# A change to a kernel

A Trainium2 kernel in raw Bass. Each change is traced through the code before it is run; then its result is given, and at the end why.

## The inputs

From the reference program:

~~~python
kernel_name = 'mk_seq_postln_d2_jaxref_r8_7caa44'
~~~

The reference program's inputs, by name, type and shape:

~~~text
L0_attn_x: float32 [4, 512, 128]
L0_attn_W_qkv: float32 [128, 384]
L0_attn_b_qkv: float32 [384]
L0_attn_W_out: float32 [128, 128]
L0_attn_b_out: float32 [128]
L0_ffn_w_gate: float32 [16, 128]
L0_ffn_w1_e: float32 [16, 64, 128]
L0_ffn_w3_e: float32 [16, 64, 128]
L0_ffn_w2_e: float32 [16, 128, 64]
L0_ffn_w1_s: float32 [128, 128]
L0_ffn_w3_s: float32 [128, 128]
L0_ffn_w2_s: float32 [128, 128]
L1_attn_Wq: float32 [128, 128]
L1_attn_bq: float32 [128]
L1_attn_Wk: float32 [128, 128]
L1_attn_bk: float32 [128]
L1_attn_Wv: float32 [128, 128]
L1_attn_bv: float32 [128]
L1_attn_Wo: float32 [128, 128]
L1_attn_bo: float32 [128]
L1_attn_random_matrix: float32 [8, 32]
L1_ffn_W: float32 [128, 128]
L1_ffn_b: float32 [128]
L1_ffn_R: float32 [8, 128]
L1_ffn_A: float32 [8, 16, 128]
L1_ffn_B: float32 [8, 128, 16]
~~~

## The kernel

This version passes the check below. Parts that the changes do not touch are left out, as marked.

~~~python
from contextlib import ExitStack
import numpy as np
import concourse.bass as bass
from concourse import mybir
P = 128
F32 = mybir.dt.float32
BF16 = mybir.dt.bfloat16
ALU = mybir.AluOpType
ACT = mybir.ActivationFunctionType
X = mybir.AxisListType.X
NB, T, D = 4, 512, 128
NT = T // P
H, DH = 16, 8
HG = 4
NG = H // HG
GROUPS = NB * NG
KROW = 96
AHEAD = 2 * HG * NT + 4
E0, F0, EP = 16, 64, 8
E1, R1 = 8, 16
# ... lines 21 to 28 left out
def columns(widths):
    at, out = 0, {}
# ... lines 31 to 34 left out
EARLY_AT, EARLY_N = columns(EARLY)
LATE_AT, LATE_N = columns(LATE)
def program(nc, x_in, xT_in, early_in, late_in, sel_in, identb_in, parts_dram, out):
    with ExitStack() as ctx:
        def sb(name, shape, dt=F32):
            return ctx.enter_context(nc.sbuf_tensor(name, shape, dt))
        def sem(name):
            return ctx.enter_context(nc.semaphore(name))
        early = sb("early", [P, EARLY_N])
        late = sb("late", [P, LATE_N])
        c_ = {k: early[:, a:b] for k, (a, b) in EARLY_AT.items()}
# ... lines 46 to 48 left out
        sel = sb("sel", [3 * E0, EP, P], BF16)
        xT = sb("xT", [P, NB * T])
# ... lines 51 to 64 left out
        attnT = sb("attnT", [P, T])
# ... lines 66 to 71 left out
        rt = sb("rt", [P, 24, NT * E0])
# ... lines 73 to 79 left out
        gate_s = A0[:, 0:2 * T].rearrange("p (i t) -> p i t", t=T)
        prod = A0[:, 2 * T:4 * T].rearrange("p (i t) -> p i t", t=T)
        hid = A0[:, 4 * T:7 * T].rearrange("p (i t) -> p i t", t=T)
        eq_ = B0[:, 0:2 * T].rearrange("p (i t) -> p i t", t=T)
        ek_ = B0[:, 2 * T:4 * T].rearrange("p (i t) -> p i t", t=T)
        gh = B0[:, 6 * T:7 * T].rearrange("p (n d) -> p n d", n=NT)
        ghT = B0[:, 7 * T:8 * T]
        QF = A1.rearrange("p (i c t) -> p i c t", i=2, c=NT)
        KF = B1[:, 0:4 * T].rearrange("p (n f) -> p n f", n=NT)
        outb = B1[:, 4 * T:8 * T].rearrange("p (n d) -> p n d", d=D)
        wqR, wkR, bias_row = (probs[:, 0, i, :] for i in range(3))
        bias_parts = probs[0:1, 1, 0:3, :].rearrange("p i t -> p (i t)").bitcast(BF16)\
# ... lines 92 to 97 stand in the diff
            sem(n) for n in ("x_ld", "res_ld", "rope_ld", "table_ld", "early_ld", "late_ld", "init_pool", "init_dve"))
        sm_full, sm_free, s_full, exp_done, pv_done, o_evac = (
            sem(n) for n in ("sm_full", "sm_free", "s_full", "exp_done", "pv_done", "o_evac"))
        ps_full = [sem(f"ps_full{i}") for i in range(8)]
        rot0_done, rot_done, v_done, maxT_done, maxp_done = (
            sem(n) for n in ("rot0_done", "rot_done", "v_done", "maxT_done", "maxp_done"))
        split_done = [sem(f"split_done{i}") for i in range(2)]
        parts_st = [sem(f"parts_st{i}") for i in range(2)]
# ... lines 106 to 124 stand in the diff
        last = NB - 1
        ropes = [("rope", b, m) for b in range(2) for m in range(4)]
        slots = [[] for _ in range(HALVES)]
        for b in range(NB):
# ... lines 129 to 140 left out
            if b:
                for i, at in enumerate((1, 3, 5, 9)):
                    slots[w + at].append(("heads", b - 1, i))
                for kind, at in (("attnT", 12), ("proj", 15), ("norm", 24), ("resT", 26)):
# ... lines 145 to 169 stand in the diff
            uses[i % 2].append(("gate_e", i, 0))
            uses[2 + i % 2].append(("up_e", i, 0))
# ... lines 172 to 184 stand in the diff
            if kind == "up_e":
                n, p = divmod(b, PAIRS)
                return (hid_done, b + 1) if p == EP else (prod_done, n * EP + p + 1)
# ... lines 188 to 199 stand in the diff
        def bank_of(u):
            return ps[turn[u][0]]
        def wait_free(eng, u):
            bank, n = turn[u]
            if n:
                eng.wait_ge(*read_out(uses[bank][n - 1]))
        def wait_full(eng, u):
            bank, n = turn[u]
            eng.wait_ge(ps_full[bank], n + 1 - sum(v[0] == "y_e" for v in uses[bank][:n]))
# ... lines 209 to 214 left out
        def _(sp):
            sp.dma_start(xT[:, 0:T], xT_in[:, 0:T]).then_inc(rope_ld, 16)
# ... lines 217 to 219 left out
            sp.dma_start(xT[:, T:2 * T], xT_in[:, T:2 * T]).then_inc(x_ld, 16)
# ... lines 221 to 224 left out
            def load_stacks(b, h0, h1, done):
                for i in range(2):
# ... lines 227 to 231 left out
                    if i == 0:
                        sp.dma_start(dst[0:9 * DH, :], src.rearrange("p d n -> (p d) n").unsqueeze(0)
                                     .to_broadcast([3, 3 * DH, n])).then_inc(done, 16)
                    else:
                        for p in range(3):
                            sp.dma_start(dst[p * 3 * DH:(p + 1) * 3 * DH, :], src[p].unsqueeze(0)
                                         .to_broadcast([3, DH, n])).then_inc(done, 16)
# ... lines 239 to 252 left out
            sp.dma_start(xT[:, 2 * T:], xT_in[:, 2 * T:]).then_inc(x_ld, 16)
# ... lines 254 to 256 left out
            for w in range(HALVES):
# ... lines 258 to 268 left out
                if w == 7:
                    sp.dma_start(late[:, :], late_in).then_inc(late_ld, 16)
                    sp.dma_start(sel[:, :, :], sel_in).then_inc(late_ld, 16)
# ... lines 272 to 275 left out
            for b in range(NB):
                sp.wait_ge(res_done[3], b + 1)
                sp.dma_start(out[b * T:(b + 1) * T, :].rearrange("(n p) d -> p n d", p=P),
                             outb[:, b * NT:(b + 1) * NT, :]).then_inc(stored, 16)
            sp.wait_ge(stored, 16 * NB)
        @block.gpsimd
        def _(pool):
            n = [0]
            def link(ins):
                n[0] += 1
                ins.then_inc(pool_chain, 1)
                pool.wait_ge(pool_chain, n[0])
            def tt(o, a, b, op):
                return nc.gpsimd.tensor_tensor(out=o, in0=a, in1=b, op=op)
            def rope_split(b, i):
# ... lines 291 to 296 left out
                nc.gpsimd.tensor_scalar(parts[:, i, 0, :], v, 1.0, None, ALU.mult).then_inc(split_done[i], 1)
            def rest_split(b, i):
# ... lines 299 to 301 left out
                nc.gpsimd.tensor_scalar(parts[:, i, 1, :], v, 1.0, None, ALU.mult).then_inc(split_done[i], 1)
                pool.wait_ge(split_done[i], 3 * b + 2)
                tt(parts[:, i, 2, :], v, parts[:, i, 1, :], ALU.subtract).then_inc(split_done[i], 1)
            def deviation(k, b):
# ... lines 306 to 314 stand in the diff
                if kind == "split":
                    rest_split(a, m)
                if kind == "norm":
                    deviation(0, a)
                if kind == "norm1":
                    deviation(1, a)
                if kind == "norm2":
                    deviation(2, a)
# ... lines 323 to 333 stand in the diff
            link(nc.gpsimd.memset(wide(QS[1], 64, KROW), 0.0))
            link(nc.gpsimd.memset(wide(KS[1], 64, KROW), 0.0))
            nc.gpsimd.memset(wide(KS[1], KROW, P), TWO_ONES).then_inc(init_pool, 1)
# ... lines 337 to 349 left out
            for w in range(HALVES):
                for s in slots[w]:
                    beside_pool(*s)
                if w == 7:
# ... lines 354 to 360 stand in the diff
        @block.tensor
        def _(pe):
            mm = nc.tensor.matmul
# ... lines 364 to 393 left out
            def values(n, half):
# ... lines 395 to 397 left out
                if half == 0:
# ... lines 399 to 402 left out
                    if kt == 0 and G:
                        pe.wait_ge(o_evac, G)
# ... lines 405 to 411 left out
            def beside_pe(kind, b, m):
# ... lines 413 to 420 left out
                if kind == "heads" and m == 0:
                    pe.wait_ge(o_evac, NG * (b + 1))
                if kind == "attnT":
                    pe.wait_ge(attn_done, NT * (b + 1))
                if kind == "AT":
                    pe.wait_ge(attn_done, NB * NT + 2 * (b + 1))
                if kind == "proj":
                    pe.wait_ge(attnT_done, b + 1)
                    if b == 0:
                        pe.wait_ge(late_ld, 48)
                if kind == "Y1":
                    pe.wait_ge(attnT_done, NB + b + 1)
                if kind in ("resT", "x2T", "x3T"):
                    pe.wait_ge(res_done[("resT", "x2T", "x3T").index(kind)], b + 1)
                if kind == "gate":
                    pe.wait_ge(resT_done, b + 1)
# ... lines 437 to 443 stand in the diff
                    pe.wait_ge(kf_done, 4 * (b + 1))
                    pe.wait_ge(v36_done, b + 1)
                if kind == "O" and m == 0:
# ... lines 447 to 453 stand in the diff
                    pe.wait_ge(ghT_done, b + 1)
                wait_free(pe, u)
                if kind == "rope":
# ... lines 457 to 540 left out
            for n in range(HALVES // 2):
# ... lines 542 to 557 left out
                for s in slots[2 * n + 1]:
                    beside_pe(*s)
            def down(i):
                b, p = divmod(i, PAIRS)
# ... lines 562 to 569 stand in the diff
                    last_ = mm(bank_of(u)[:, t * D:(t + 1) * D], hid[:, i % 3, t * P:(t + 1) * P], w2,
                               start=(p == 0 and t == 0), stop=(p == EP and t == NT - 1), skip_group_check=True)
                last_.then_inc(down_done, 1)
            pe.wait_ge(exp_done, HALVES)
            pe.wait_ge(sm_free, GROUPS * HG * NT)
            for i in range(NB * PAIRS):
                b, p = divmod(i, PAIRS)
                for kind, w, ws in (("gate_e", "w1", "w1s"), ("up_e", "w3", "w3s")):
# ... lines 578 to 580 left out
                    mm(bank_of(u)[:, :], wt, xT[:, b * T:(b + 1) * T], start=True, stop=True).then_inc(fullness(u), 1)
                if p < EP:
# ... lines 583 to 586 left out
                    mm(bank_of(u)[:, :], sel[:, p, :], cT[:, b, :], start=True, stop=True).then_inc(fullness(u), 1)
# ... lines 588 to 595 left out
        def _(act):
            fn = nc.scalar.activation
            def exps(w):
# ... lines 599 to 602 left out
                fn(probs[:, n % 2, 2 * hf:2 * hf + 2, :], psum[:, 2 * hf:2 * hf + 2, :], ACT.Exp,
                   scale=float(DH) ** -0.5).then_inc(exp_done, 1)
            def outputs(G):
                b = G // NG
                act.wait_ge(pv_done, NT * (G + 1))
                if b >= 2 and G % NG == 0:
                    wait_full(act, ("heads", b - 2, 3))
                fn(OU[:, b % 2, G % NG, :], ps[6][:, :], ACT.Copy).then_inc(o_evac, 1)
            def beside_act(kind, a, m):
                u = (kind, a, m)
                if kind == "rope" and a:
                    wait_full(act, u)
                    act.wait_ge(split_done[m // 2], 3 * a)
                    fn(rot[:, m, :], bank_of(u)[:, :], ACT.Identity, bias=c_["b_rope"][:, m:m + 1]).then_inc(rot_done, 1)
                if kind in ("attnT", "AT"):
                    wait_full(act, u)
                    if kind == "AT" and a:
                        wait_full(act, ("Y1", a - 1, 0))
                    if kind == "AT" and not a:
                        wait_full(act, ("proj", last, 0))
                    if kind == "attnT" and a:
                        wait_full(act, ("proj", a - 1, 0))
                    fn(attnT[:, :], bank_of(u)[:, :], ACT.Copy).then_inc(attnT_done, 1)
                if kind in ("resT", "x2T", "x3T"):
# ... lines 627 to 633 stand in the diff
                        act.wait_ge(cparts_done, a)
                    fn(rt[:, 0, :], bank_of(u)[:, 0:NT * E0], ACT.Exp, scale=-1.0).then_inc(expneg_done, 1)
                if kind == "combine":
                    wait_full(act, u)
                    fn(cT[:, a, :], bank_of(u)[0:3 * E0, :], ACT.Copy).then_inc(cT_done, 1)
                if kind == "wR":
                    wait_full(act, u)
                    fn((wqR, wkR)[m][:, :], bank_of(u)[:, :], ACT.Copy).then_inc(wr_done, 1)
                if kind == "K":
# ... lines 643 to 646 left out
                    fn(ek_[:, i % 2, :], bank_of(u)[:, :], ACT.Exp, bias=minus1[:, 0:1]).then_inc(expk_done, 1)
                if kind == "Q":
                    i = 4 * a + m
                    wait_full(act, u)
                    if i >= 2:
                        act.wait_ge(qf_done, i - 1)
# ... lines 653 to 659 stand in the diff
                        wait_full(act, ("Y2", a - 1, 0))
                    fn(ghT[:, :], bank_of(u)[:, :], ACT.Copy).then_inc(ghT_done, 1)
            act.wait_ge(init_dve, 1)
            fn(rt[:, 23, 0:1], minus1[:, 0:1], ACT.Exp)
# ... lines 664 to 667 left out
            for n in range(HALVES // 2):
# ... lines 669 to 676 left out
                for s in slots[2 * n + 1]:
                    beside_act(*s)
            for i in range(NB * PAIRS):
                u = ("gate_e", i, 0)
# ... lines 681 to 687 stand in the diff
                beside_act(*s)
        @block.vector
        def _(dve):
            V = nc.vector
            n = [0]
            def link(ins):
                n[0] += 1
                ins.then_inc(dve_chain, 1)
                dve.wait_ge(dve_chain, n[0])
            def after(ins):
                n[0] += 1
                at = n[0]
# ... lines 700 to 730 stand in the diff
                dve.wait_ge(sum_done[k], b + 1)
                for t in range(NT):
                    ins = V.bn_stats(stats[:, t, :], z[:, b % 2, t, :])
                    if t < NT - 1:
                        yield
                yield from after(ins)
                for t in range(NT):
                    ins = V.bn_aggr(mv[:, b, t, :], stats[:, t, :])
                ins.then_inc(stat_done[k], 1)
                yield
            def normalise(k, b):
                dve.wait_ge(rstd_done[k], b + 1)
                target = outb if k == 3 else res
                for t in range(NT):
                    ins = V.tensor_scalar(target[:, b * NT + t, :], z[:, b % 2, t, :], mv[:, b, t, 0:1],
                                          rstd[:, b, t:t + 1], ALU.subtract, ALU.mult)
# ... lines 747 to 759 stand in the diff
                yield from after(tt(eq, eq, le, ALU.mult))
                yield from after(tt(gt, gt, eq, ALU.add))
            def route(a):
                dve.wait_ge(expneg_done, a + 1)
                s = r3(1, E0)
                yield from after(V.tensor_scalar(rt[:, 0, :], rt[:, 0, :], 1.0, None, ALU.add))
                yield from after(V.reciprocal(rt[:, 1, :], rt[:, 0, :]))
                sg = rt[:, 1, :].rearrange("p (g e) -> p g e", e=4)
                pr = rt[:, 2:4, :].rearrange("p a n -> p (a n)")[:, 0:96].rearrange("p (g e) -> p g e", e=6)
                tt(pr[:, :, 0:3], sg[:, :, 0:3], sg[:, :, 1:4], ALU.add)
                tt(pr[:, :, 3:5], sg[:, :, 0:2], sg[:, :, 2:4], ALU.add)
                gs = r3(4, 8)
                V.memset(gs[:, :, 4:8], -1.0)
                yield from after(tt(pr[:, :, 5:6], sg[:, :, 0:1], sg[:, :, 3:4], ALU.add))
                yield from after(V.tensor_reduce(out=gs[:, :, 0:4], in_=pr.rearrange("p (t g) e -> p t g e", g=4), axis=X,
                                                 op=ALU.max))
                m8 = r3(5, 8)
# ... lines 777 to 783 stand in the diff
                mk = rt[:, 12, :].rearrange("p (t g e) -> p t g e", g=4, e=4)
                s44 = rt[:, 1, :].rearrange("p (t g e) -> p t g e", g=4, e=4)
                yield from after(tt(mk, s44, allow.unsqueeze(3).to_broadcast([P, NT, 4, 4]), ALU.mult))
                yield from after(tt(mk, mk, am1.unsqueeze(3).to_broadcast([P, NT, 4, 4]), ALU.add))
                masked = r3(12, E0)
# ... lines 789 to 795 stand in the diff
                yield from after(V.reduce_sum(tot, w, X))
                yield from after(V.tensor_scalar(tot, tot, 1e-6, None, ALU.add))
                yield from after(V.reciprocal(tot, tot))
                yield from after(tt(w, w, tot.unsqueeze(2).to_broadcast([P, NT, E0]), ALU.mult))
                if a:
                    wait_full(dve, ("combine", a - 1, 0))
                yield from after(V.tensor_copy(cparts[:, :, 0:E0], w))
                yield from after(tt(w, w, cparts[:, :, 0:E0], ALU.subtract))
                yield from after(V.tensor_copy(cparts[:, :, E0:2 * E0], w))
                tt(cparts[:, :, 2 * E0:], w, cparts[:, :, E0:2 * E0], ALU.subtract).then_inc(cparts_done, 1)
# ... lines 806 to 837 stand in the diff
                dve.wait_ge(sm_full, u + 1)
                if i == 0 and G >= 4:
# ... lines 840 to 842 left out
            def split_max(G):
                u = ("max", G, 0)
                wait_full(dve, u)
                if G >= 2:
                    dve.wait_ge(maxrow_ld[G % 2], 48 * (G // 2))
                    dve.wait_ge(maxp_done, G - 1)
                v = maxT[:, G % 2, :]
                o = maxp[:, G % 2, :, :]
                m = bank_of(u)[0:HG * NT, 0:P]
                yield from after(V.tensor_copy(o[:, 0, :], m))
                tt(v, m, o[:, 0, :], ALU.subtract).then_inc(maxT_done, 1)
                yield
                dve.wait_ge(maxT_done, G + 1)
                yield from after(V.tensor_copy(o[:, 1, :], v))
                tt(o[:, 2, :], v, o[:, 1, :], ALU.subtract).then_inc(maxp_done, 1)
                yield
# ... lines 859 to 865 stand in the diff
                        dve.wait_ge(table_ld, 16)
                    V.scalar_tensor_tensor(out=rot[:, m, :], in0=bank_of(u)[:, :], scalar=c_["b_rope"][:, m:m + 1],
                                           in1=c_["cos"] if m % 2 == 0 else c_["sin"],
                                           op0=ALU.add, op1=ALU.mult).then_inc(rot0_done, 1)
                    if m % 2:
# ... lines 871 to 879 left out
                        tt(parts[:, i, 2, :], v, parts[:, i, 1, :], ALU.subtract).then_inc(split_done[i], 1)
                if kind == "val":
# ... lines 882 to 884 left out
                    tt(VA[a % 2][:, :, :, 0:DH], bank_of(u)[:, :].rearrange("p (t h d) -> p t h d", t=NT, d=DH),
                       c_["bv_row"].rearrange("p (h d) -> p h d", d=DH).unsqueeze(1).to_broadcast([P, NT, H, DH]),
                       ALU.add).then_inc(v_done, 1)
                if kind == "heads":
                    wait_full(dve, u)
                    if a >= 2 and m == 0:
                        wait_full(dve, ("attnT", a - 2, 0))
                    v = bank_of(u)[:, :].rearrange("p (h c) -> p h c", c=32)
                    link(V.reciprocal(rden[:, m, :], v[:, :, DH]))
                    tt(attn[:, a % 2, m, :].rearrange("p (h d) -> p h d", d=DH), v[:, :, 0:DH],
                       rden[:, m, :].unsqueeze(2).to_broadcast([P, H, DH]), ALU.mult).then_inc(attn_done, 1)
                if kind in ("proj", "Y1", "Y2"):
# ... lines 897 to 913 stand in the diff
                        dve.wait_ge(kb_done, m)
                    V.tensor_scalar(bias_row[:, :], bank_of(u)[:, :], 1.0, None, ALU.add).then_inc(row_done, 1)
# ... lines 916 to 920 left out
                    tt(o[:, 2, :], v, o[:, 1, :], ALU.subtract).then_inc(kb_done, 1)
                if kind == "K":
                    i = 4 * a + m
                    dve.wait_ge(expk_done, i + 1)
                    if a and m == 0:
                        wait_full(dve, ("KV", a - 1, 0))
# ... lines 927 to 929 left out
                if kind == "V":
                    wait_full(dve, u)
                    if a:
                        wait_full(dve, ("KV", a - 1, 0))
                    tt(V36[:, :, :, 0:HG * DH], bank_of(u)[:, :].rearrange("p (t c d) -> p t c d", t=NT, c=NG),
                       c_["bv1_row"].rearrange("p (c d) -> p c d", c=NG).unsqueeze(1).to_broadcast([P, NT, NG, HG * DH]),
                       ALU.add).then_inc(v36_done, 1)
                    step(3)
                if kind == "Q":
                    i = 4 * a + m
                    dve.wait_ge(expq_done, i + 1)
                    if a >= 2 and m == 0:
                        wait_full(dve, ("O", a - 2, 1))
# ... lines 943 to 945 left out
                if kind == "KV":
                    wait_full(dve, u)
                    if a:
                        wait_full(dve, ("O", a - 1, 1))
                    tt(KVB[:, :, :], bank_of(u)[:, 0:4 * KVW].rearrange("p (c k) -> p c k", k=KVW),
                       c_["mask"].unsqueeze(1).to_broadcast([P, NG, KVW]), ALU.mult).then_inc(kvb_done, 1)
                    step(8)
                if kind == "O":
                    wait_full(dve, u)
                    if m == 0 and a >= 2:
                        wait_full(dve, ("AT", a - 2, 0))
# ... lines 957 to 960 left out
                    for t in range(2):
                        ins = tt(attn[:, a % 2, 2 * m + t, :].rearrange("p (c h d) -> p c h d", h=HG, d=DH),
                                 v[:, 4 * t:4 * t + 4, 0:32].rearrange("p c (h d) -> p c h d", d=DH),
                                 rt[:, 21, 16 * t:16 * t + 16].rearrange("p (c h) -> p c h", h=HG).unsqueeze(3)
                                 .to_broadcast([P, NG, HG, DH]), ALU.mult)
                    ins.then_inc(attn_done, 1)
                    step(8)
# ... lines 968 to 977 stand in the diff
                beside_dve(*s)
            dve.wait_ge(early_ld, 16)
            beside_dve("val", 0, 0)
# ... lines 981 to 986 left out
            for w in range(HALVES):
                for i in range(2):
                    if AHEAD + 2 * w + i < GROUPS * HG * NT:
                        reduce_scores(AHEAD + 2 * w + i)
# ... lines 991 to 1017 stand in the diff
def rows(v):
    return np.broadcast_to(np.asarray(v)[None, :], (P, v.shape[0]))
def kernel(**inputs):
# ... lines 1021 to 1047 left out
    def reset(e):
# ... lines 1049 to 1052 left out
    late = dict(w_out=a["L0_attn_W_out"], bout_row=rows(a["L0_attn_b_out"]), wg=a["L0_ffn_w_gate"].T,
# ... lines 1054 to 1056 left out
                bq_rep=np.broadcast_to(a["L1_attn_bq"][:, None], (D, P)), bk_rep=np.broadcast_to(a["L1_attn_bk"][:, None], (D, P)),
                bv1_row=rows(a["L1_attn_bv"]), bo1_row=rows(a["L1_attn_bo"]), mask=mask,
                lr=a["L1_ffn_R"].T, la=a["L1_ffn_A"].reshape(E1 * R1, D).T, lw=a["L1_ffn_W"].T,
# ... lines 1060 to 1066 stand in the diff
        "in_early": np.ascontiguousarray(np.concatenate([early[k] for k in EARLY], 1)),
        "in_late": np.ascontiguousarray(np.concatenate([late[k] for k in LATE], 1)),
        "in_sel": sel.reshape(3 * E0, EP, P).astype(bf), "in_identb": np.eye(P).astype(bf),
# ... lines 1070 to 1077 left out
~~~

## The check

Each version is built for the chip and then run in the instruction-level simulator with its race detector on. The run must end, and the outputs must be finite and agree with the reference within bounds. A version can fail by a data race, a semaphore race, a deadlock, NaN or inf, wrong values, a read of memory that it has not written, or a refusal by the build. The simulator fills memory that was never written with NaN and refuses most reads of bytes that still belong to an earlier tile.

## Change 1, to the kernel above

~~~diff
--- before.py
+++ after.py
@@ -92,6 +92,7 @@
             .rearrange("p (q i t) -> p q i t", q=2, i=3)
         bias_stack = probs[0:3, 1, 3, :].bitcast(BF16).rearrange("p (q t) -> p q t", q=2)
         gate8 = sb("gate8", [P, NT, E1])
+        rl = sb("rl", [P, 11, NT * E1])
         psum = ctx.enter_context(nc.psum_tensor("psum", [P, 8, 512], F32))
         ps = [psum[:, i, :] for i in range(8)]
         x_ld, res_ld, rope_ld, table_ld, early_ld, late_ld, init_pool, init_dve = (
@@ -106,19 +107,22 @@
         qk_ld = [sem(f"qk_ld{i}") for i in range(2)]
         qk_first = sem("qk_first")
         maxrow_ld = [sem(f"maxrow_ld{i}") for i in range(2)]
-        attn_done, attnT_done, resT_done = (sem(n) for n in ("attn_done", "attnT_done", "resT_done"))
+        attn_done, attnT_done, resT_done, x2T_done, x3T_done = (
+            sem(n) for n in ("attn_done", "attnT_done", "resT_done", "x2T_done", "x3T_done"))
         sum_done = [sem(f"sum_done{k}") for k in range(4)]
         stat_done = [sem(f"stat_done{k}") for k in range(4)]
         rstd_done = [sem(f"rstd_done{k}") for k in range(4)]
         res_done = [sem(f"res_done{k}") for k in range(4)]
         expneg_done, cparts_done, cT_done = (sem(n) for n in ("expneg_done", "cparts_done", "cT_done"))
-        silu_done, prod_done, hid_done, down_done = (sem(n) for n in ("silu_done", "prod_done", "hid_done", "down_done"))
+        tanh_done, gated_done, prod_done, hid_done, down_done = (
+            sem(n) for n in ("tanh_done", "gated_done", "prod_done", "hid_done", "down_done"))
         dve_chain, pool_chain = (sem(n) for n in ("dve_chain", "pool_chain"))
         wr_done, row_done, kb_done, ks_ld, expq_done, qf_done, expk_done, kf_done, v36_done, kvb_done = (
             sem(n) for n in ("wr_done", "row_done", "kb_done", "ks_ld", "expq_done", "qf_done", "expk_done",
                              "kf_done", "v36_done", "kvb_done"))
-        lsub_done, lexp_done, gh_done, ghT_done, stored, bias_done = (
-            sem(n) for n in ("lsub_done", "lexp_done", "gh_done", "ghT_done", "stored", "bias_done"))
+        lh_done, lsub_done, lexp_done, gh_done, ghT_done, stored = (
+            sem(n) for n in ("lh_done", "lsub_done", "lexp_done", "gh_done", "ghT_done", "stored"))
+        bias_done = [sem(f"bias_done{k}") for k in range(4)]
         MISC = 7
         HALVES = GROUPS * NT * 2
         PAIRS = EP + 1
@@ -145,25 +149,32 @@
                     slots[w + at].append((kind, b - 1, 0))
         for at, kind, b in ((1, "gate", 0), (16, "combine", 0), (17, "gate", 1), (31, "combine", 1)):
             slots[32 * last + at].append((kind, b, 0))
-        beside = [[] for _ in range(NB * PAIRS)]
-        for at, kind, b, i in ((1, "heads", 3, 0), (1, "heads", 3, 1), (2, "heads", 3, 2), (2, "heads", 3, 3),
-                               (3, "attnT", 3, 0), (7, "proj", 3, 0), (8, "norm", 3, 0),
-                               (9, "resT", 3, 0), (9, "chunk", 0, 0), (11, "norm1", 0, 0), (12, "x2T", 0, 0), (12, "gate", 2, 0),
-                               (13, "wR", 0, 0), (14, "wR", 0, 1), (15, "kb", 0, 0), (17, "combine", 2, 0), (17, "kb", 0, 1),
-                               (18, "chunk", 1, 0), (20, "norm1", 1, 0), (21, "x2T", 1, 0), (21, "gate", 3, 0),
-                               (26, "combine", 3, 0), (27, "chunk", 2, 0), (29, "norm1", 2, 0), (30, "x2T", 2, 0)):
+        beside = [[] for _ in range(NB * PAIRS + 4)]
+        for at, kind, b, i in ((0, "gate", 2, 0), (1, "heads", 3, 0), (1, "heads", 3, 1), (2, "heads", 3, 2), (2, "heads", 3, 3),
+                               (3, "attnT", 3, 0), (4, "wR", 0, 0), (5, "wR", 0, 1), (5, "proj", 3, 0), (6, "kb", 0, 0),
+                               (7, "kb", 0, 1), (7, "norm", 3, 0), (8, "combine", 2, 0), (9, "resT", 3, 0),
+                               (13, "gate", 3, 0), (20, "combine", 3, 0)):
             beside[at].append((kind, b, i))
-        layer2 = []
-        for n in range(NB + 2):
-            for kind, b, c in (("chunk", n + last, 0), ("K", n, 0), ("AT", n - 1, 0), ("K", n, 1), ("Y1", n - 1, 0), ("K", n, 2),
-                               ("ghT", n - 2, 0), ("K", n, 3), ("norm1", n + last, 0), ("V", n, 0), ("norm2", n - 1, 0),
-                               ("Y2", n - 2, 0), ("Q", n, 0), ("x2T", n + last, 0), ("Q", n, 1), ("x3T", n - 1, 0), ("Q", n, 2),
-                               ("norm3", n - 2, 0), ("lg", n - 1, 0), ("Q", n, 3), ("KV", n, 0), ("O", n, 0), ("O", n, 1)):
-                if 0 <= b < NB:
-                    layer2.append((kind, b, c))
+        a_round = (("K", 0, 0), ("AT", 1, 0), ("K", 0, 1), ("Y1", 1, 0), ("K", 0, 2), ("ghT", 2, 0), ("K", 0, 3), ("V", 0, 0),
+                   ("norm2", 1, 0), ("Y2", 2, 0), ("Q", 0, 0), ("Q", 0, 1), ("x3T", 1, 0), ("Q", 0, 2), ("norm3", 2, 0),
+                   ("lg", 1, 0), ("Q", 0, 3), ("KV", 0, 0), ("O", 0, 0), ("O", 0, 1))
+        round_at = (4, 4, 5, 5, 5, 6, 6, 7, 7, 7, 8, 8, 9, 9, 9, 10, 10, 11, 11, 12)
+        for n in range(NB):
+            w = PAIRS * (n + 1)
+            for at, kind in ((0, "chunk"), (2, "norm1"), (3, "x2T")):
+                beside[w + at].append((kind, n, 0))
+            if n + 1 < NB:
+                for (kind, back, c), at in zip(a_round, round_at):
+                    if n >= back:
+                        beside[w + at].append((kind, n - back, c))
+        layer2 = [s for one in beside[NB * PAIRS:] for s in one]
+        del beside[NB * PAIRS:]
+        crowded = {s for one in beside for s in one} | set(layer2)
+        for n in range(last, NB + 2):
+            layer2 += [(kind, n - back, c) for kind, back, c in a_round if 0 <= n - back < NB]
         uses = [[] for _ in range(8)]
         in_misc = ("rope", "val", "max", "heads", "attnT", "proj", "resT", "gate", "combine", "wR", "kb", "x2T")
-        uses[MISC] = [s for one in [[("val", 0, 0), ("max", 0, 0)]] + slots + beside for s in one if s[0] in in_misc]
+        uses[MISC] = [s for one in [[("val", 0, 0), ("max", 0, 0)]] + slots for s in one if s[0] in in_misc]
         for s in ropes:
             uses[s[2]].append(s)
         for i in range(NB * PAIRS):
@@ -172,13 +183,23 @@
             if i % PAIRS < EP:
                 uses[4].append(("comb_e", i, 0))
         for b in range(NB):
-            uses[5 + b % 2].append(("y_e", b, 0))
+            uses[5].append(("y_e", b, 0))
         bank_for = {"K": 2, "Q": 0, "V": 4, "KV": 5, "O": 5, "AT": 7, "Y1": 4, "x3T": 7, "lg": 5, "ghT": 7, "Y2": 6, "x2T": 7}
-        for kind, b, c in layer2:
-            if kind in bank_for:
-                uses[bank_for[kind] + (c % 2 if kind in "KQO" else 0)].append((kind, b, c))
-            if kind == "lg":
-                uses[7].append(("lh", b, 0))
+        swap = 0
+        for one in beside + [layer2]:
+            for kind, b, c in one:
+                if kind in in_misc:
+                    bank = MISC
+                elif kind not in bank_for:
+                    continue
+                elif (kind, b, c) in crowded:
+                    swap = 0 if kind == "lg" else 1 - swap
+                    bank = 6 + swap
+                else:
+                    bank = bank_for[kind] + (c % 2 if kind in "KQO" else 0)
+                uses[bank].append((kind, b, c))
+                if kind == "lg":
+                    uses[7].append(("lh", b, 0))
         turn = {u: (bank, n) for bank in range(8) for n, u in enumerate(uses[bank])}
         def read_out(u):
             kind, b, c = u
@@ -188,12 +209,12 @@
             return {"rope": (rot_done, 4 * (b - 1) + c + 1) if b else (rot0_done, c + 1), "val": (v_done, b + 1), "max": (maxT_done, b + 1),
                     "heads": (attn_done, NT * b + c + 1), "attnT": (attnT_done, b + 1), "proj": (sum_done[0], b + 1),
                     "resT": (resT_done, b + 1), "gate": (expneg_done, b + 1), "combine": (cT_done, b + 1),
-                    "gate_e": (silu_done, b + 1), "comb_e": (hid_done, b + 1), "y_e": (sum_done[1], b + 1),
-                    "x2T": (resT_done, NB + b + 1), "wR": (wr_done, c + 1),
+                    "gate_e": (gated_done, b + 1), "comb_e": (hid_done, b + 1), "y_e": (sum_done[1], b + 1),
+                    "x2T": (x2T_done, b + 1), "wR": (wr_done, c + 1),
                     "kb": (row_done, c + 1), "Q": (qf_done, 4 * b + c + 1), "K": (kf_done, 4 * b + c + 1),
                     "V": (v36_done, b + 1), "KV": (kvb_done, b + 1), "O": (attn_done, NB * NT + 2 * b + c + 1),
-                    "AT": (attnT_done, NB + b + 1), "Y1": (sum_done[2], b + 1), "x3T": (resT_done, 2 * NB + b + 1),
-                    "lg": (lsub_done, b + 1), "lh": (gh_done, b + 1), "ghT": (ghT_done, b + 1),
+                    "AT": (attnT_done, NB + b + 1), "Y1": (sum_done[2], b + 1), "x3T": (x3T_done, b + 1),
+                    "lg": (lsub_done, b + 1), "lh": (lh_done, b + 1), "ghT": (ghT_done, b + 1),
                     "Y2": (sum_done[3], b + 1)}[kind]
         def sm_bank(u):
             return ps[(4, 5, 0, 1, 2, 3)[u % 6] if u < HG * NT else 4 + u % 2]
@@ -306,9 +327,9 @@
                 pool.wait_ge(stat_done[k], b + 1)
                 link(nc.gpsimd.tensor_scalar(var[:, b, :], mv[:, b, :, 1], LN_EPS, None, ALU.add))
                 tt(rstd[:, b, :], var[:, b, :], minus_half[:, :], ALU.pow).then_inc(rstd_done[k], 1)
-            def add_row(name, b):
+            def add_row(name, k, b):
                 v = res[:, b * NT:(b + 1) * NT, :]
-                tt(v, v, c_[name].unsqueeze(1).to_broadcast([P, NT, D]), ALU.add).then_inc(bias_done, 1)
+                tt(v, v, c_[name].unsqueeze(1).to_broadcast([P, NT, D]), ALU.add).then_inc(bias_done[k], 1)
             def beside_pool(kind, a, m):
                 if kind == "rope" and m % 2 == 1 and a:
                     rope_split(a, m // 2)
@@ -323,11 +344,11 @@
                 if kind == "norm3":
                     deviation(3, a)
                 if kind == "x2T":
-                    pool.wait_ge(resT_done, NB + a + 1)
-                    add_row("bo1_row", a)
+                    pool.wait_ge(x2T_done, a + 1)
+                    add_row("bo1_row", 2, a)
                 if kind == "x3T":
-                    pool.wait_ge(resT_done, 2 * NB + a + 1)
-                    add_row("lb_row", a)
+                    pool.wait_ge(x3T_done, a + 1)
+                    add_row("lb_row", 3, a)
             link(nc.gpsimd.memset(minus_half[:, :], -0.5))
             nc.gpsimd.memset(wide(KS[0], 64, KROW), 0.0).then_inc(init_pool, 1)
             pool.wait_ge(init_pool, 1)
@@ -354,7 +375,7 @@
                     pool.wait_ge(res_ld, 16)
                     pool.wait_ge(late_ld, 48)
                 if w % 32 == 7:
-                    add_row("bout_row", w // 32)
+                    add_row("bout_row", 0, w // 32)
             for one in beside + [layer2]:
                 for s in one:
                     beside_pool(*s)
@@ -437,7 +458,7 @@
                 if kind == "combine":
                     pe.wait_ge(cparts_done, b + 1)
                 if kind == "K" and m == 0:
-                    pe.wait_ge(resT_done, NB + b + 1)
+                    pe.wait_ge(x2T_done, b + 1)
                     pe.wait_ge(wr_done, 2)
                     pe.wait_ge(ks_ld, 48)
                 if kind == "KV":
@@ -447,7 +468,7 @@
                     pe.wait_ge(kvb_done, b + 1)
                     pe.wait_ge(qf_done, 4 * (b + 1))
                 if kind == "lg":
-                    pe.wait_ge(resT_done, 2 * NB + b + 1)
+                    pe.wait_ge(x3T_done, b + 1)
                 if kind == "ghT":
                     pe.wait_ge(gh_done, b + 1)
                 if kind == "Y2":
@@ -562,8 +583,6 @@
                 pe.wait_ge(hid_done, i + 1)
                 u = ("y_e", b, 0)
                 if p == 0:
-                    if b == 1:
-                        pe.wait_ge(o_evac, GROUPS)
                     wait_free(pe, u)
                 w2 = c_["w2s"] if p == EP else c_["w2"][:, p * D:(p + 1) * D]
                 for t in range(NT):
@@ -627,7 +646,8 @@
                     wait_full(act, u)
                     if kind == "x2T":
                         act.wait_ge(down_done, (a + 1) * PAIRS)
-                    fn(xT[:, a * T:(a + 1) * T], bank_of(u)[:, :], ACT.Copy).then_inc(resT_done, 1)
+                    fn(xT[:, a * T:(a + 1) * T], bank_of(u)[:, :], ACT.Copy)\
+                        .then_inc({"resT": resT_done, "x2T": x2T_done, "x3T": x3T_done}[kind], 1)
                 if kind == "gate":
                     wait_full(act, u)
                     if a:
@@ -653,7 +673,11 @@
                     fn(eq_[:, i % 2, :], bank_of(u)[:, :], ACT.Exp, bias=minus1[:, 0:1]).then_inc(expq_done, 1)
                 if kind == "lg":
                     act.wait_ge(lsub_done, a + 1)
-                    fn(rt[:, 1, 0:NT * E1], rt[:, 0, 0:NT * E1], ACT.Exp).then_inc(lexp_done, 1)
+                    fn(rl[:, 1, :], rl[:, 0, :], ACT.Exp).then_inc(lexp_done, 1)
+                    wait_full(act, ("lh", a, 0))
+                    if a:
+                        wait_full(act, ("ghT", a - 1, 0))
+                    fn(gh.rearrange("p n d -> p (n d)"), bank_of(("lh", a, 0))[:, :], ACT.Copy).then_inc(lh_done, 1)
                 if kind == "ghT":
                     wait_full(act, u)
                     if a:
@@ -681,7 +705,7 @@
                 wait_full(act, u)
                 if i >= 2:
                     act.wait_ge(hid_done, i - 1)
-                fn(gate_s[:, i % 2, :], bank_of(u)[:, :], ACT.Silu).then_inc(silu_done, 1)
+                fn(gate_s[:, i % 2, :], bank_of(u)[:, :], ACT.Tanh, scale=0.5).then_inc(tanh_done, 1)
                 for s in beside[i]:
                     beside_act(*s)
             for s in layer2:
@@ -700,31 +724,28 @@
                 ins.then_inc(dve_chain, 1)
                 yield
                 dve.wait_ge(dve_chain, at)
-            running = []
+            urgent, routing = [], []
             def step(count):
                 for _ in range(count):
-                    while running and next(running[0], "end") == "end":
-                        running.pop(0)
-                        if not running:
-                            return
-            def finish():
-                while running:
+                    while urgent or routing:
+                        chain = urgent or routing
+                        if next(chain[0], "end") != "end":
+                            break
+                        chain.pop(0)
+            def finish(everything=False):
+                while urgent or everything and routing:
                     step(1)
             def tt(o, a, b, op):
                 return V.tensor_tensor(out=o, in0=a, in1=b, op=op)
-            def r3(k, e):
-                return rt[:, k, 0:NT * e].rearrange("p (t e) -> p t e", e=e)
+            def r3(k, e, tile=rt):
+                return tile[:, k, 0:NT * e].rearrange("p (t e) -> p t e", e=e)
             def add_residual(k, b, y):
-                if k == 1:
-                    dve.wait_ge(res_done[0], b + 1)
-                else:
-                    dve.wait_ge(bias_done, NB * (0, 0, 1, 2)[k] + b + 1)
-                if k == 3:
-                    dve.wait_ge(res_done[2], b + 1)
-                elif b >= 2:
-                    dve.wait_ge(res_done[3 if k == 2 else k], b - 1)
-                elif k:
-                    dve.wait_ge(res_done[k - 1], b + 3)
+                dve.wait_ge(*((res_done[0] if k == 1 else bias_done[k]), b + 1))
+                if k == 0 and b >= 2:
+                    dve.wait_ge(res_done[0], b - 1)
+                if k:
+                    k0, b0 = {1: ((0, b + 2), (2, b - 2)), 2: ((1, b), (3, b - 2)), 3: ((1, b + 2), (2, b))}[k][b >= 2]
+                    dve.wait_ge(res_done[k0], b0 + 1)
                 tt(z[:, b % 2, :, :], y.rearrange("p (t d) -> p t d", d=D), res[:, b * NT:(b + 1) * NT, :], ALU.add)\
                     .then_inc(sum_done[k], 1)
             def statistics(k, b):
@@ -747,13 +768,13 @@
                     if t == NT - 1:
                         ins.then_inc(res_done[k], 1)
                     yield
-            def top(vals, m8, k, e, at, reset):
+            def top(tile, vals, m8, k, e, at, reset):
                 thr = m8[:, :, k - 1:k].to_broadcast([P, NT, e])
-                gt, eq, inc, le = (r3(at + i, e) for i in range(4))
-                cnt = rt[:, at + 4, 0:NT]
+                gt, eq, inc, le = (r3(at + i, e, tile) for i in range(4))
+                cnt = tile[:, at + 4, 0:NT]
                 tt(eq, vals, thr, ALU.is_equal)
                 yield from after(tt(gt, vals, thr, ALU.is_gt))
-                V.tensor_tensor_scan(rt[:, at + 2, 0:NT * e], c_[reset], rt[:, at + 1, 0:NT * e], 0.0, ALU.mult, ALU.add)
+                V.tensor_tensor_scan(tile[:, at + 2, 0:NT * e], c_[reset], tile[:, at + 1, 0:NT * e], 0.0, ALU.mult, ALU.add)
                 yield from after(V.reduce_sum(cnt, gt, X))
                 yield from after(V.tensor_scalar(cnt, cnt, -1.0, float(k), ALU.mult, ALU.add))
                 yield from after(tt(le, inc, cnt.unsqueeze(2).to_broadcast([P, NT, e]), ALU.is_le))
@@ -777,7 +798,7 @@
                 for t in range(NT):
                     ins = V.max(m8[:, t, :], gs[:, t, :])
                 yield from after(ins)
-                yield from top(gs, m8, 2, 8, 6, "reset8")
+                yield from top(rt, gs, m8, 2, 8, 6, "reset8")
                 allow = r3(6, 8)[:, :, 0:4]
                 am1 = r3(11, 4)
                 V.tensor_scalar(am1, allow, -1.0, None, ALU.add)
@@ -789,7 +810,7 @@
                 for t in range(NT):
                     ins = V.max(m8[:, t, :], masked[:, t, :])
                 yield from after(ins)
-                yield from top(masked, m8, 4, E0, 13, "reset16")
+                yield from top(rt, masked, m8, 4, E0, 13, "reset16")
                 w = r3(18, E0)
                 yield from after(tt(w, s, r3(13, E0), ALU.mult))
                 tot = rt[:, 19, 0:NT]
@@ -806,32 +827,24 @@
                 yield
             def lora_gates(b):
                 dve.wait_ge(lexp_done, b + 1)
-                e = r3(1, E1)
-                tot = rt[:, 3, 0:NT]
+                e = r3(1, E1, rl)
+                tot = rl[:, 3, 0:NT]
                 yield from after(V.reduce_sum(tot, e, X))
                 yield from after(V.reciprocal(tot, tot))
                 yield from after(tt(gate8[:, :, :], e, tot.unsqueeze(2).to_broadcast([P, NT, E1]), ALU.mult))
-                m8 = r3(5, 8)
+                m8 = r3(5, 8, rl)
                 for t in range(NT):
                     ins = V.max(m8[:, t, :], gate8[:, t, :])
                 yield from after(ins)
-                yield from top(gate8[:, :, :], m8, 2, E1, 6, "reset8")
-                yield from after(tt(gate8[:, :, :], gate8[:, :, :], r3(6, E1), ALU.mult))
+                yield from top(rl, gate8[:, :, :], m8, 2, E1, 6, "reset8")
+                yield from after(tt(gate8[:, :, :], gate8[:, :, :], r3(6, E1, rl), ALU.mult))
                 yield from after(V.reduce_sum(tot, gate8[:, :, :], X))
                 yield from after(V.tensor_scalar(tot, tot, 1e-6, None, ALU.add))
                 yield from after(V.reciprocal(tot, tot))
                 yield from after(tt(gate8[:, :, :], gate8[:, :, :], tot.unsqueeze(2).to_broadcast([P, NT, E1]), ALU.mult))
-                u = ("lh", b, 0)
-                wait_full(dve, u)
-                if b:
-                    wait_full(dve, ("ghT", b - 1, 0))
-                for t in range(NT):
-                    ins = tt(gh[:, t, :].rearrange("p (e r) -> p e r", r=R1),
-                             bank_of(u)[:, t * P:(t + 1) * P].rearrange("p (e r) -> p e r", r=R1),
-                             gate8[:, t, :].unsqueeze(2).to_broadcast([P, E1, R1]), ALU.mult)
-                    if t < NT - 1:
-                        yield
-                ins.then_inc(gh_done, 1)
+                dve.wait_ge(lh_done, b + 1)
+                v = gh.rearrange("p n (e r) -> p n e r", r=R1)
+                tt(v, v, gate8[:, :, :].unsqueeze(3).to_broadcast([P, NT, E1, R1]), ALU.mult).then_inc(gh_done, 1)
                 yield
             def reduce_scores(u):
                 G, i = divmod(u, HG * NT)
@@ -859,7 +872,7 @@
             def beside_dve(kind, a, m):
                 u = (kind, a, m)
                 if kind == "max":
-                    running.insert(0, split_max(a))
+                    urgent.insert(0, split_max(a))
                 if kind == "rope" and a == 0:
                     wait_full(dve, u)
                     if m == 0:
@@ -897,17 +910,17 @@
                     wait_full(dve, u)
                     k = {"proj": 0, "Y1": 2, "Y2": 3}[kind]
                     add_residual(k, a, bank_of(u)[:, :])
-                    running.append(statistics(k, a))
+                    urgent.append(statistics(k, a))
                 if kind == "chunk":
                     dve.wait_ge(down_done, (a + 1) * PAIRS)
                     add_residual(1, a, bank_of(("y_e", a, 0))[:, :])
-                    running.append(statistics(1, a))
+                    urgent.append(statistics(1, a))
                 if kind in ("norm", "norm1", "norm2", "norm3", "resT", "x2T", "x3T", "combine", "ghT"):
-                    finish()
+                    finish(kind in ("combine", "ghT"))
                 if kind[:4] == "norm":
-                    running.append(normalise(int(kind[4:] or 0), a))
+                    urgent.append(normalise(int(kind[4:] or 0), a))
                 if kind == "gate":
-                    running.append(route(a))
+                    routing.append(route(a))
                 if kind == "kb":
                     wait_full(dve, u)
                     if m:
@@ -968,10 +981,10 @@
                 if kind == "lg":
                     wait_full(dve, u)
                     lg = bank_of(u)[:, 0:NT * E1].rearrange("p (t e) -> p t e", e=E1)
-                    mx = rt[:, 2, 0:NT]
+                    mx = rl[:, 2, 0:NT]
                     link(V.tensor_reduce(out=mx, in_=lg, axis=X, op=ALU.max))
-                    tt(r3(0, E1), lg, mx.unsqueeze(2).to_broadcast([P, NT, E1]), ALU.subtract).then_inc(lsub_done, 1)
-                    running.append(lora_gates(a))
+                    tt(r3(0, E1, rl), lg, mx.unsqueeze(2).to_broadcast([P, NT, E1]), ALU.subtract).then_inc(lsub_done, 1)
+                    routing.append(lora_gates(a))
             V.memset(minus1[:, :], -1.0).then_inc(init_dve, 1)
             V.memset(wide(QS[0], 64, KROW), 0.0).then_inc(init_dve, 1)
             for s in ropes[:4]:
@@ -991,27 +1004,31 @@
                     step(2)
                 for s in slots[w]:
                     beside_dve(*s)
-            finish()
             for i in range(NB * PAIRS):
                 b, p = divmod(i, PAIRS)
-                u = ("up_e", i, 0)
-                dve.wait_ge(silu_done, i + 1)
+                g, u = ("gate_e", i, 0), ("up_e", i, 0)
+                dve.wait_ge(tanh_done, i + 1)
+                h_ = gate_s[:, i % 2, :]
+                V.scalar_tensor_tensor(out=h_, in0=h_, scalar=1.0, in1=bank_of(g)[:, :], op0=ALU.add, op1=ALU.mult)\
+                    .then_inc(gated_done, 1)
+                step(1)
                 wait_full(dve, u)
+                dve.wait_ge(gated_done, i + 1)
                 if i >= 3:
                     dve.wait_ge(down_done, i - 2)
                 if p == EP:
-                    tt(hid[:, i % 3, :], gate_s[:, i % 2, :], bank_of(u)[:, :], ALU.mult).then_inc(hid_done, 1)
+                    V.scalar_tensor_tensor(out=hid[:, i % 3, :], in0=h_, scalar=0.5, in1=bank_of(u)[:, :],
+                                           op0=ALU.mult, op1=ALU.mult).then_inc(hid_done, 1)
                 else:
-                    tt(prod[:, i % 2, :], gate_s[:, i % 2, :], bank_of(u)[:, :], ALU.mult).then_inc(prod_done, 1)
+                    tt(prod[:, i % 2, :], h_, bank_of(u)[:, :], ALU.mult).then_inc(prod_done, 1)
                     step(2)
                     dve.wait_ge(prod_done, b * EP + p + 1)
                     c = ("comb_e", i, 0)
                     wait_full(dve, c)
                     tt(hid[:, i % 3, :], prod[:, i % 2, :], bank_of(c)[:, :], ALU.mult).then_inc(hid_done, 1)
-                step(4)
+                step(3)
                 for s in beside[i]:
                     beside_dve(*s)
-            finish()
             for s in layer2:
                 beside_dve(*s)
             finish()
@@ -1060,7 +1077,7 @@
                 lb=a["L1_ffn_B"].transpose(0, 2, 1).reshape(E1 * R1, D), lb_row=rows(a["L1_ffn_b"]), reset8=reset(E1))
     sel = np.zeros((3, E0, EP, P), np.float32)
     for e in range(E0):
-        sel[:, e, e // 2, (e % 2) * F0:(e % 2 + 1) * F0] = 1.0
+        sel[:, e, e // 2, (e % 2) * F0:(e % 2 + 1) * F0] = 0.5
     bf = ml_dtypes.bfloat16
     arrays = {
         "in_x": np.ascontiguousarray(x), "in_xT": np.ascontiguousarray(x.T),
~~~

### Trace

1. Hunks in order.
- `rl` `[P, 11, NT*E1]` is added.
- Semaphores: `x2T_done`, `x3T_done`, `tanh_done`, `gated_done` and `lh_done` are added, `silu_done` goes, and `bias_done` becomes four.
- Schedule: `beside` gains four rows, and most second-layer work moves beside the expert loop.
- Banks: every `y_e` sits in bank 5, crowded work alternates 6/7, and `lh` stays in 7.
- `read_out` and the Pool `add_row` counts follow the new names.
- PE waits are renamed, and the `o_evac` wait in `down` goes.
- ACT: Tanh replaces Silu, and `lg` also copies `lh` into `gh`.
- DVE: `urgent` and `routing` queues, new `z` waits, `top` takes a tile, `lora_gates` works in `rl`, the gate is formed in two instructions.
- `sel` holds 0.5.

2. `rl` space and rows. A row has 4*8 = 32 floats, so 11 rows take 1408 bytes per partition, which is small growth. Rows used are 0, 1, 2, 3, 5 and, from `top(rl, ..., 6, ...)`, 6 to 10. Row 10 is the last of eleven. Row 0 is written by the subtract in `lg`, row 1 by the ACT Exp after `lsub_done`, and row 3 by `reduce_sum`, all before their reads. The net increase is seven semaphores against the 256 on the core, of which some are reserved.

3. Gate arithmetic. ACT writes tanh(x/2). DVE forms `(h_ + 1) * x` from `bank_of(g)`, which is 2*silu(x). For p < 8, `comb_e` carries 0.5 through `sel`, and 0.5 is exact in bf16. For p = 8 the instruction has `scalar=0.5`. Both paths scale exactly once. Each DVE instruction has one PSUM tensor, as the Trainium skill's PSUM page requires.

4. Gate ordering. Can PE overwrite the gate bank while DVE reads it? `gate_e` i+2 shares the bank and waits `gated_done` i+1, which the DVE read increments after `tanh_done`. The ACT read is before that, so ACT and DVE never read the bank together. In place on SBUF, `dve.wait_ge(gated_done, i + 1)` precedes the product read. For slot reuse at i = 2, ACT waits `hid_done` 1, which follows the product of trip 0. At i = 35 it waits 34. These accesses are ordered.

5. Rows of `beside`. There are 40 rows. For n = 2, w = 27 and offset 12 gives 39; for n = 3, w = 36 and `x2T` lands at 39. All indices fit. Rows 36 to 39 become the head of `layer2`, followed by rounds 3, 4 and 5. `crowded` holds K 0..2, AT/Y1 0..1 and ghT 0, while the tail begins K 3, AT 2, ghT 1, so no use is listed twice.

6. Bank 6 and the removed wait. Its old tenant is the value accumulator, evacuated by `outputs`. The first crowded use is K(0,0) at row 13; `swap` becomes 1, giving bank 7, and K(0,1) at row 14 takes bank 6. On PE, `heads` 3 at row 1 already executed `pe.wait_ge(o_evac, NG * (b + 1))`, which is 16 = GROUPS. The removed wait is covered earlier on the same queue.

7. Bank 5 for all `y_e`. `down(9)` waits `sum_done[1]` >= 1, `down(18)` >= 2, `down(27)` >= 3. Chunk 2 is in DVE row 27, after x3T 0 and Q(0,2). Q needs PE row 27 through ACT. Does PE run `down(27)` before its row 27? The call order is in left-out lines 588 to 595. The printed lag (`down_done` i-2 at trip i, chunk b only at row 9(b+1)) fits `down(i-1)` in trip i, in which case PE row 27 precedes `down(27)`. This is not proved by printed lines, but nothing printed shows the reverse. In the tail, bank 5 follows `y_e` 3, and `wait_full` subtracts those four entries.

8. Banks 6/7 in the crowd. Each use waits for its list predecessor in that bank. Can a predecessor's reader need later PE work? `lg` takes bank 6 and `lh` bank 7. `lh` is now read by ACT in the same `lg` entry, and `lh_done` frees it. If the reader were still the end of `lora_gates`, the next user of 7 could stall behind a deferred chain; the new copy removes that. Other readers run in their own list entry.

9. `lh` to `gh`. ACT waits `lh` full and, for a > 0, ghT a-1 full, so PE has read the old `gh`. ghT a-1 is at index 5 of round a+1 and `lg` a at index 15 of that round, so PE reaches it first. DVE waits `lh_done`, multiplies in place and raises `gh_done`. `gh` holds 512 floats, equal to the bank, and the multiply has three free dimensions `[4, 8, 16]`. The access closes.

10. Reuse of `rl` and `gate8`. `lg` 1 comes at row 37, `ghT` 0 at row 33. `finish(kind in ("combine", "ghT"))` drains `routing` at row 33, so `lora_gates` 0 ends before row 0 is rewritten. In the tail the order within a round is again ghT b-2, then lg b-1. `rt` is no longer shared with these gates; printed `route` rows end at 19, and O's rows are 20 and 21.

11. Slots of `z`, k and b by trip:
- chunk 0 (row 9) waits `res_done[0]` >= 3.
- chunk 1 (18) waits >= 4, with norm 3 at row 7 drained by combine 2 at row 8.
- Y1 0 (23) waits `res_done[1]` >= 1, norm1 0 being at 11.
- chunk 2 (27) waits `res_done[2]` >= 1. norm2 0 is queued at 25, and x3T 0, placed before chunk 2 in row 27, calls `finish`.
- Y2 0 (34) waits `res_done[1]` >= 3, and x2T 2 at row 30 drained it.
- chunk 3 (36) waits `res_done[2]` >= 2, and x3T 1 precedes it in that row.
- Y1 2 waits `res_done[3]` >= 1. norm3 0 is queued at 36 and drained by norm1 3.
- Y2 1 waits `res_done[1]` >= 4, Y1 3 waits `res_done[3]` >= 2, Y2 2 and Y2 3 wait for normalise 2 of their own batch.
In every case the wait names the preceding tenant of slot b%2, and its chain has been drained before DVE blocks.

12. Queue changes. Does removing both mid `finish()` calls lose work? combine 1, in the last slot half, drains everything before gate 2 is queued at row 0. Combine 2 at row 8 precedes gate 3 at 13, so two routes never overlap in `rt`. An `urgent` chain pausing a route is harmless, since each dependent route instruction waits its own `dve_chain` count. The last `finish()` leaves no needed chain: ghT 3 drained `lora_gates` 3.

13. Split counters. With interleaving, x2T 1 (row 21) comes before x3T 0 (row 27) but x2T 2 (30) after it; one shared `resT_done` would miscount. The three semaphores each count one kind in batch order. `bias_done[k]` likewise has a single Pool writer per k, with batches in order, and `add_residual` waits b+1.

14. Early overwrites of `xT`, `probs`, `B0`. x2T a writes its own batch after `down_done` 9(a+1), when that batch's expert reads are over. wR at row 4 writes `probs` after the last `pv_done` wait in `outputs`. `eq_`, `ek_`, `gh` and `ghT` are in B0, while live `gate_s`, `prod` and `hid` are in A0, so moving layer 2 beside the experts overlaps none of the printed views. The placement of V36 and KVB is left out.

15. Weighing. No printed line yields a fault. The riskiest new access is the single `y_e` bank beside the crowded rows; its reuse is guarded by `sum_done[1]` through `read_out`, with the residual doubt of the unseen `down` call order. The next is `z` reuse, closed by the table in `add_residual`. The forecast is a pass, with deadlock the main alternative.

Verdict before the run: it passes the check (chance of passing: 82 in 100).

### Result

The version passed the check.

## Why change 1 passed

A near version deadlocked:

~~~text
DeadlockException: Deadlock detected!
simulate(): machine quiescent with 58 timeline(s) still parked — deadlock:
  core 0 I-196: parked on SemWait { wait: SyncWait { sync_type: semaphore, id: 156, ant_name: Some("res_done3"), wait_mode: sem_ge_imm, wait_value: Some(1), wait_reg: None }, receive_overhead_ns: 0 }
  core 0 I-2689: parked on SemWait { wait: SyncWait { sync_type: semaphore, id: 179, ant_name: Some("gh_done"), wait_mode: sem_ge_imm, wait_value: Some(1), wait_reg: None }, receive_overhead_ns: 29 }
[cut]
~~~

From that version to this one:

~~~diff
--- before.py
+++ after.py
@@ -121,6 +121,6 @@
             sem(n) for n in ("wr_done", "row_done", "kb_done", "ks_ld", "expq_done", "qf_done", "expk_done",
                              "kf_done", "v36_done", "kvb_done"))
-        lsub_done, lexp_done, gh_done, ghT_done, stored = (
-            sem(n) for n in ("lsub_done", "lexp_done", "gh_done", "ghT_done", "stored"))
+        lh_done, lsub_done, lexp_done, gh_done, ghT_done, stored = (
+            sem(n) for n in ("lh_done", "lsub_done", "lexp_done", "gh_done", "ghT_done", "stored"))
         bias_done = [sem(f"bias_done{k}") for k in range(4)]
         MISC = 7
@@ -215,5 +215,5 @@
                     "V": (v36_done, b + 1), "KV": (kvb_done, b + 1), "O": (attn_done, NB * NT + 2 * b + c + 1),
                     "AT": (attnT_done, NB + b + 1), "Y1": (sum_done[2], b + 1), "x3T": (x3T_done, b + 1),
-                    "lg": (lsub_done, b + 1), "lh": (gh_done, b + 1), "ghT": (ghT_done, b + 1),
+                    "lg": (lsub_done, b + 1), "lh": (lh_done, b + 1), "ghT": (ghT_done, b + 1),
                     "Y2": (sum_done[3], b + 1)}[kind]
         def sm_bank(u):
@@ -675,4 +675,8 @@
                     act.wait_ge(lsub_done, a + 1)
                     fn(rl[:, 1, :], rl[:, 0, :], ACT.Exp).then_inc(lexp_done, 1)
+                    wait_full(act, ("lh", a, 0))
+                    if a:
+                        wait_full(act, ("ghT", a - 1, 0))
+                    fn(gh.rearrange("p n d -> p (n d)"), bank_of(("lh", a, 0))[:, :], ACT.Copy).then_inc(lh_done, 1)
                 if kind == "ghT":
                     wait_full(act, u)
@@ -839,15 +843,7 @@
                 yield from after(V.reciprocal(tot, tot))
                 yield from after(tt(gate8[:, :, :], gate8[:, :, :], tot.unsqueeze(2).to_broadcast([P, NT, E1]), ALU.mult))
-                u = ("lh", b, 0)
-                wait_full(dve, u)
-                if b:
-                    wait_full(dve, ("ghT", b - 1, 0))
-                for t in range(NT):
-                    ins = tt(gh[:, t, :].rearrange("p (e r) -> p e r", r=R1),
-                             bank_of(u)[:, t * P:(t + 1) * P].rearrange("p (e r) -> p e r", r=R1),
-                             gate8[:, t, :].unsqueeze(2).to_broadcast([P, E1, R1]), ALU.mult)
-                    if t < NT - 1:
-                        yield
-                ins.then_inc(gh_done, 1)
+                dve.wait_ge(lh_done, b + 1)
+                v = gh.rearrange("p n (e r) -> p n e r", r=R1)
+                tt(v, v, gate8[:, :, :].unsqueeze(3).to_broadcast([P, NT, E1, R1]), ALU.mult).then_inc(gh_done, 1)
                 yield
             def reduce_scores(u):
~~~

The easiest place to break was bank 7 just after `lg` 0, beside trip 28. There `swap = 0 if kind == "lg" else 1 - swap` puts `lg` 0 in bank 6, `lh` 0 is appended to bank 7, and the next entry, Q(1,3), takes bank 7.

The rule comes from the code: PE's `wait_free` for Q(1,3) waits for whatever `read_out` names for `lh` 0. In the near version that was `gh_done` 1, raised only at the end of `lora_gates`. DVE's `lg` entry merely appends that generator. Its next entry, Q(1,3), begins with `dve.wait_ge(expq_done, i + 1)`, and nothing steps the generator in between. ACT's `expq_done` for Q(1,3) needs PE's Q(1,3), so the cycle closes on every schedule. The message shows an instruction parked on `gh_done` >= 1, likely this PE wait; `res_done3` >= 1 is likely the store waiting downstream.

Here ACT copies `lh` inside its own `lg` entry and raises `lh_done`, needing only `lsub_done` from DVE's `lg` entry. The bank is freed without the generator.

The starting kernel also used `gh_done`, but Q(1,3) sat in bank 1, and `step(8)` calls at KV and O followed before the next round's bank 7 users.

On a chip. No chip run of this version is shown, and a pass in the simulator leaves that open.

The trace in hindsight. The forecast was right. Step 8 decided it, naming the copy that stops "the next user of 7" from stalling "behind a deferred chain"; it did not name Q(1,3) or show that the stall would be certain. Step 9 supports it with `lh_done`.

Step 7 is false in "after x3T 0 and Q(0,2)": round n = 1 gives Q(1,2). The order argument is unchanged. Step 7 also rested on left-out lines for the call order of `down`; the pass settles that no deadlock follows there, and that the unseen placement of V36 and KVB in step 14 breaks nothing in the simulator.

To carry over. When work is interleaved and PSUM banks reassigned, take each bank's next user and check that the increment freeing it does not sit in a deferred generator that the same engine can advance only after a wait on that user.
